# A change to a kernel

A Trainium2 kernel in raw Bass. Each change is traced through the code before it is run; then its result is given, and at the end why.

## The inputs

From the reference program:

~~~python
kernel_name = 'mk_xattn_ffn_d1_seqx_r8_75fbd6'
~~~

The reference program's inputs, by name, type and shape:

~~~text
x: float32 [2, 512, 128]
ctx_1024: float32 [2, 154, 128]
L0_xattn_ln_m_g: float32 [128]
L0_xattn_ln_m_b: float32 [128]
L0_xattn_ln_l_g: float32 [128]
L0_xattn_ln_l_b: float32 [128]
L0_xattn_Wq: float32 [128, 1024]
L0_xattn_Wkv: float32 [128, 2048]
L0_xattn_Wout: float32 [1024, 128]
L0_ffn_Wg: float32 [128, 8]
L0_ffn_W1: float32 [8, 128, 256]
L0_ffn_b1: float32 [8, 256]
L0_ffn_W2: float32 [8, 256, 128]
L0_ffn_b2: float32 [8, 128]
~~~

## The kernel

This version passes the check below. Parts that the changes do not touch are left out, as marked.

~~~python
from contextlib import ExitStack
import concourse.bass as bass
from concourse import mybir
F32 = mybir.dt.float32
F32R = mybir.dt.float32r
ALU = mybir.AluOpType
ACT = mybir.ActivationFunctionType
AX = mybir.AxisListType
P = 128
B, N, D = 2, 512, 128
M = 154
H, HD = 16, 64
PAIRS = H // 2
STEPS = PAIRS * B
J = N + M
# ... lines 16 to 21 stand in the diff
HC = HID // P
EPS = 1e-5
SCALE = HD ** -0.5
GROUPS = KT // 2
UNITS = 6
TURN = 32
RING = 8
# ... lines 29 to 47 stand in the diff
            return stack.enter_context(nc.sbuf_tensor(name, shape, dt))
        def ps(name, shape):
            return stack.enter_context(nc.psum_tensor(name, shape, F32))
        def sem(name):
            return stack.enter_context(nc.semaphore(name))
        x_tok = sb("x_tok", [P, B, QT, D])
        acc = x_tok
        ctx_tok = sb("ctx_tok", [CP, B, CT, D])
        rows = sb("rows", [E * HC + 4, P])
        cols = sb("cols", [P, E * HC + 4])
        ident = sb("ident", [P, P])
# ... lines 59 to 65 left out
        moments = sb("moments", [P, B, QT + CT, 2])
        var_eps = sb("var_eps", [P, B, QT + CT])
        rstd = sb("rstd", [P, B, QT + CT])
        normed = sb("normed", [P, B, QT + CT, D])
        kv_t = sb("kv_t", [P, B, J])
        kv_hi = sb("kv_hi", [P, B, J], F32R)
# ... lines 72 to 74 left out
        wqk_lo = sb("wqk_lo", [P, 2, 2, P], F32R)
        wv_raw = sb("wv_raw", [P, 2 * P])
        wv_hi = sb("wv_hi", [P, 2, 2 * P], F32R)
# ... lines 78 to 84 stand in the diff
        probs = sb("probs", [P, RING, 2, N])
        psum_acc = sb("psum_acc", [P, 2, 2, N])
        recips = sb("recips", [P, 2, N])
        o_t = sb("o_t", [P, B, PAIRS, N])
        wout_sb = sb("wout_sb", [P, PAIRS, D])
# ... lines 90 to 110 left out
        sc = ps("sc", [P, 2, 2, N])
        mx = ps("mx", [P, 2, N])
        pj = ps("pj", [P, N])
        o_ps = ps("o_ps", [P, N])
        first_k = [sc[:, 0, half, :] for half in range(2)]
        x1_ps = [mx[:, 0, :], o_ps[:, :]]
# ... lines 117 to 129 left out
        cols_ready = sem("cols_ready")
# ... lines 131 to 133 left out
        rstd_ready = sem("rstd_ready")
        normed_ready = sem("normed_ready")
        normed1_ready = sem("normed1_ready")
        norm_turned = sem("norm_turned")
        kv_ready = sem("kv_ready")
        kv_hi_ready = sem("kv_hi_ready")
        kv_lo_ready = sem("kv_lo_ready")
        wqk_hi_ready = sem("wqk_hi_ready")
        wqk_split = sem("wqk_split")
        wqk0_hi_ready = sem("wqk0_hi_ready")
        wqk0_split = sem("wqk0_split")
        wv0_hi_ready = sem("wv0_hi_ready")
        wv0_split = sem("wv0_split")
        wv_hi_ready = sem("wv_hi_ready")
        wv_split = sem("wv_split")
        q_ready = sem("q_ready")
        k_ready = sem("k_ready")
        v_ready = sem("v_ready")
        q_hi_done = sem("q_hi_done")
        q_lo_done = sem("q_lo_done")
        k_hi_done = sem("k_hi_done")
        k_lo_done = sem("k_lo_done")
        v_copied = sem("v_copied")
        mx_ready = sem("mx_ready")
        max_done = sem("max_done")
        neg_ready = sem("neg_ready")
        neg_turned = sem("neg_turned")
        row_done = sem("row_done")
# ... lines 162 to 167 left out
        sum_copied = sem("sum_copied")
        recip_done = sem("recip_done")
        o_norm = sem("o_norm")
        out_proj = sem("out_proj")
        x1_ready = sem("x1_ready")
# ... lines 173 to 176 left out
        x2_hi = sem("x2_hi")
        x2_lo = sem("x2_lo")
        logits_ready = sem("logits_ready")
        gate_sub = sem("gate_sub")
        gate_exp = sem("gate_exp")
        score_ready = sem("score_ready")
        score_turned = sem("score_turned")
        score_copied = sem("score_copied")
# ... lines 185 to 188 left out
        y_ready = sem("y_ready")
        acc_v = sem("acc_v")
        stored = sem("stored")
        block = stack.enter_context(nc.Block())
# ... lines 193 to 202 stand in the diff
                sp.dma_start(x_tok[:, b], x[b].rearrange("(t p) d -> p t d", p=P)).then_inc(x_in[b], 16)
                if b == 0:
                    sp.dma_start(ctx_tok[:, :, :, :].rearrange("p b t d -> p (b t) d"),
                                 ctx_in.rearrange("b (t p) d -> p (b t) d", p=CP)).then_inc(ctx_loaded, 16)
            sp.dma_start(rows[0:E * HC, :], b1.rearrange("e (c p) -> (e c) p", p=P)).then_inc(rows_loaded, 16)
# ... lines 208 to 228 left out
            sp.dma_start(w2_sb[:, :, :], w2.rearrange("e (c p) d -> p (e c) d", p=P)).then_inc(tail_loaded, 16)
            sp.dma_start(wg_sb[:, :], wg).then_inc(tail_loaded, 16)
            sp.dma_start(b2_sb[:, :], b2).then_inc(tail_loaded, 16)
            for e in range(2):
                load_w1(e)
# ... lines 234 to 247 stand in the diff
                pe.matmul(out_ap, st_hi, mv_hi, start=True, stop=False)
                pe.matmul(out_ap, st_hi, mv_lo, start=False, stop=False)
                return pe.matmul(out_ap, st_lo, mv_hi, start=False, stop=True)
            def project_q(n, bank=pj):
                b, w = batch_of(n), pair_of(n) % 2
                three(bank[:, :], wqk_hi[:, w, 0, :], wqk_lo[:, w, 0, :], kv_hi[:, b, 0:N], kv_lo[:, b, 0:N]) \
                    .then_inc(q_ready, 1)
            def project_k(n, half, bank=pj):
# ... lines 256 to 270 stand in the diff
                pe.wait_ge(k_hi_done, 2 * n + (1 if u < QT else 2))
                tiles = [u] if u < QT else [2 * (u - QT), 2 * (u - QT) + 1]
# ... lines 273 to 285 stand in the diff
                    pe.wait_ge(q_lo_done, s + 1)
                    pe.wait_ge(k_lo_done, 2 * (s + 1))
                e = s * KT + kt
                if e >= 2:
                    pe.wait_ge(exp_done, e - 1)
                at = slice(kt * KP, (kt + 1) * KP)
                for k_part, q_part in ((0, 0), (0, 1), (1, 0)):
                    for h in range(2):
                        r = slice(h * HD, (h + 1) * HD)
                        pe.matmul(sc[0:KP, kt % 2, h, :], k_pair[r, s % QKB, k_part, at],
                                  q_pair[r, s % QKB, q_part, :], start=(k_part + q_part == 0), stop=False)
            def shift(s, g):
                if g == 0:
                    pe.wait_ge(row_done, s + 1)
                for n in range(4):
                    r = slice(n * TURN, (n + 1) * TURN)
                    mm = pe.matmul(sc[0:KP, n // 2, n % 2, :], ones_r[r, :], max_row[r, s % 2, :],
# ... lines 303 to 319 stand in the diff
                pe.wait_ge(added, (KT - 1) * (s + 1))
                for h in range(2):
                    mm = pe.matmul(bank[h * HD:(h + 1) * HD, :], ones[0:KP, :], psum_acc[0:KP, s % 2, h, :],
                                   start=True, stop=True)
                mm.then_inc(sum_ready, 1)
            pe.wait_ge(consts, 1)
            pe.wait_ge(rows_loaded, 16 * 5)
# ... lines 327 to 335 stand in the diff
                        at = slice((n - QT) * CP, (n - QT + 1) * CP)
                        mm = pe.transpose(bank[:, 1, at], normed[0:CP, b, n, :], ident[0:CP, 0:CP])
                    if n in (QT - 1, QT + CT - 1):
                        mm.then_inc(norm_turned, 1)
            turn_inputs(0, mx)
            pe.wait_ge(kv_lo_ready, 1)
            pe.wait_ge(wqk0_split, 1)
            project_q(0)
            project_k(0, 0, first_k[0])
# ... lines 345 to 417 stand in the diff
                        pe.wait_ge(v_copied, v_count(*v_thirds(s, 0)))
# ... lines 419 to 424 stand in the diff
                pv(s, 1)
# ... lines 426 to 437 stand in the diff
                if made:
                    lead(s + 2, 1)
                shift(s, 2)
                if made:
                    if s >= 1:
                        pe.wait_ge(sum_copied, s)
                    else:
                        pe.wait_ge(k_lo_done, 2 * (s + 2) + 1)
# ... lines 446 to 467 stand in the diff
                    pe.wait_ge(sum_copied, STEPS - 1)
                for t in range(QT):
                    mm = pe.transpose(pj[:, t * P:(t + 1) * P], normed[:, b, t, :], ident[:, :])
                mm.then_inc(x2_turned, 1)
# ... lines 472 to 485 stand in the diff
            def bias_term(b):
                pe.wait_ge(score_copied, b + 1)
                pe.wait_ge(x2_lo, b + 1)
                for t in range(QT):
                    mm = pe.matmul(pj[:, t * P:(t + 1) * P], score_t[:, b, t * P:(t + 1) * P],
# ... lines 491 to 505 left out
            def expert_out(g):
                e = g % E
                if g >= 2:
                    pe.wait_ge(acc_v, QT * (g - 1))
                else:
                    pe.wait_ge(gate_sub if g else x1_ready, 1)
# ... lines 512 to 548 stand in the diff
        def _(act):
            act.dma_start(wqk_raw[:, 0, 0], wq_pair[:, 0]).then_inc(wqk_loaded[0], 16)
# ... lines 551 to 554 left out
            def q_high(n):
                act.wait_ge(q_ready, n + 1)
                act.activation(q_pair[:, n % QKB, 0, :], pj[:, :], ACT.Copy, scale=SCALE).then_inc(q_hi_done, 1)
            def k_high(n, half, bank=pj):
# ... lines 559 to 567 stand in the diff
                act.wait_ge(shifted, s * GROUPS + kt // 2 + 1)
                if e >= RING:
                    act.wait_ge(pv_done, e - RING + 1)
                    r = e - RING
                    act.wait_ge(added, (KT - 1) * (r // KT) + max(r % KT, 1))
                act.activation(probs[0:KP, e % RING, :, :], sc[0:KP, kt % 2, :, :], ACT.Exp).then_inc(exp_done, 1)
            def copy_output(s):
                act.wait_ge(pv_done, KT * (s + 1))
                act.copy(o_t[:, batch_of(s), pair_of(s), :], o_ps[:, :]).then_inc(o_copied, 1)
# ... lines 577 to 585 left out
            def inputs_high(b):
                for i, at in enumerate([slice(0, N), slice(N, J)]):
                    act.wait_ge(kv_ready, 2 * b + i + 1)
                    act.copy(kv_hi[:, b, at], kv_t[:, b, at]).then_inc(kv_hi_ready, 1)
            inputs_high(0)
            q_high(0)
            k_high(0, 0, first_k[0])
# ... lines 593 to 615 stand in the diff
                if made:
                    q_high(s + 2)
                exponent(s, 1)
                if s >= 1:
                    copy_output(s - 1)
# ... lines 621 to 625 left out
                if made:
                    k_high(s + 2, 0)
                exponent(s, 3)
                if s >= 1:
                    copy_sum(s - 1)
                exponent(s, 4)
# ... lines 632 to 645 stand in the diff
                    act.wait_ge(y_ready, (n - FR) // HC + 1)
                act.activation(relu_ring[:, n % FR, :], hid_ps[:, n % 4, :], ACT.Relu,
                               bias=cols[:, n % (E * HC):n % (E * HC) + 1]).then_inc(relu_done, 1)
            def copy_scores(b):
# ... lines 650 to 655 stand in the diff
                for c in range(HC):
# ... lines 657 to 667 stand in the diff
            own = [0]
            def chained(op):
# ... lines 670 to 679 left out
            def apply_norm(b, tiles):
                for n, tile in tiles:
                    r = tile.shape[0]
                    dve.tensor_scalar(normed[0:r, b, n, :], tile, moments[0:r, b, n, 0:1],
                                      rstd[0:r, b, n:n + 1], ALU.subtract, ALU.mult).then_inc(normed_ready, 1)
            def q_low(n):
                dve.wait_ge(q_hi_done, n + 1)
                dve.scalar_tensor_tensor(q_pair[:, n % QKB, 1, :], pj[:, :], SCALE,
                                         q_pair[:, n % QKB, 0, :].bitcast(F32),
                                         ALU.mult, ALU.subtract).then_inc(q_lo_done, 1)
            def k_low(n, half, bank=pj):
                dve.wait_ge(k_hi_done, 2 * n + half + 1)
# ... lines 692 to 708 stand in the diff
                for copy in range(2):
                    dve.tensor_reduce(neg_max[:, copy, :, 0:QT], part_max[:, :, :, :].rearrange("p a h t -> p h t a"),
                                      AX.X, ALU.min).then_inc(neg_ready, 1)
# ... lines 712 to 718 stand in the diff
                dve.wait_ge(exp_done, e + 1)
                dve.wait_ge(added, (KT - 1) * s + kt - 1)
                dve.tensor_tensor(psum_acc[0:KP, s % 2, :, :], psum_acc[0:KP, s % 2, :, :],
                                  probs[0:KP, e % RING, :, :], ALU.add).then_inc(added, 1)
            def reciprocal(s, c):
                dve.wait_ge(sum_copied, s + 1)
                at = recips[:, s % 2, c * P:(c + 1) * P]
                dve.reciprocal(at, at).then_inc(recip_done, 1)
            chained(dve.memset(moments[:, :, :, :], 1.0))
            dve.memset(neg_max[:, :, :, :], 0.0)
            def input_tiles(b):
                return [(t, x_tok[:, b, t, :]) for t in range(QT)] + \
                       [(QT + t, ctx_tok[:, b, t, :]) for t in range(CT)]
# ... lines 732 to 750 left out
            inputs_gained(0, mx)
            dve.wait_ge(wqk0_hi_ready, 1)
            dve.tensor_tensor(wqk_lo[:, 0, :, :], wqk_raw[:, 0, :, :], wqk_hi[:, 0, :, :].bitcast(F32),
                              ALU.subtract).then_inc(wqk0_split, 1)
            for i, at in enumerate([slice(0, N), slice(N, J)]):
# ... lines 756 to 808 stand in the diff
            def x1_and_moments(b, bank):
                dve.wait_ge(out_proj, b + 1)
                dve.tensor_tensor(acc[:, b].rearrange("p t d -> p (t d)"), bank,
                                  x_tok[:, b].rearrange("p t d -> p (t d)"), ALU.add).then_inc(x1_ready, 1)
                dve.wait_ge(x1_ready, b + 1)
# ... lines 814 to 816 left out
            def norm_x1(b):
                dve.wait_ge(rstd_ready, B + b + 1)
                apply_norm(b, [(t, acc[:, b, t, :]) for t in range(QT)])
# ... lines 820 to 829 left out
            def gate_end(b):
# ... lines 831 to 845 left out
                chained(dve.scalar_tensor_tensor(g_top[:, b], g_rank[:, b], float(TOPK), g_prob[:, b],
                                                 ALU.is_lt, ALU.mult))
                chained(dve.tensor_reduce(g_tsum[:, b, :], g_top[:, b], AX.X, ALU.add))
                chained(dve.reciprocal(g_trec[:, b, :], g_tsum[:, b, :]))
                dve.tensor_tensor(score[:, b], g_top[:, b],
                                  g_trec[:, b, :].unsqueeze(2).to_broadcast([P, QT, E]), ALU.mult) \
# ... lines 852 to 857 stand in the diff
            def add_expert(g):
                b, e = g // E, g % E
# ... lines 860 to 889 stand in the diff
        def _(pool):
            pool.memset(ident[:, :], 0.0).then_inc(setup_p, 1)
# ... lines 892 to 903 left out
            def split_qk(p):
# ... lines 905 to 909 left out
                pool.tensor_tensor(wqk_lo[:, p % 2, :, :], wqk_raw[:, p % 2, :, :],
                                   wqk_hi[:, p % 2, :, :].bitcast(F32), ALU.subtract).then_inc(wqk_split, 1)
            for b in range(B):
                pool.wait_ge(var_ready, 2 * (b + 1))
                pool.tensor_tensor(rstd[:, b, :], var_eps[:, b, :], half_power[:, :], ALU.pow) \
# ... lines 915 to 929 stand in the diff
                                   ALU.subtract).then_inc(kv_lo_ready, 1)
# ... lines 931 to 937 stand in the diff
                                   ALU.subtract).then_inc(wv_split, 1)
            def split_w1(e):
# ... lines 940 to 944 left out
            def gather(s, kt):
                e = s * KT + kt
                pool.wait_ge(exp_done, e + 1)
                if kt == 1:
                    if s >= 2:
                        pool.wait_ge(sum_ready, s - 1)
                    first = probs[0:KP, (e - 1) % RING, :, :]
                else:
                    pool.wait_ge(added, (KT - 1) * s + kt - 1)
                    first = psum_acc[0:KP, s % 2, :, :]
                pool.tensor_tensor(psum_acc[0:KP, s % 2, :, :], first, probs[0:KP, e % RING, :, :], ALU.add) \
                    .then_inc(added, 1)
            def normalise(s):
                pool.wait_ge(o_copied, s + 1)
                pool.wait_ge(recip_done, RC * (s + 1))
# ... lines 960 to 973 stand in the diff
                    normalise(s - 2)
# ... lines 975 to 982 stand in the diff
                    normalise(STEPS - 1)
                pool.wait_ge(var_ready, 2 * B + b + 1)
                pool.tensor_tensor(rstd[:, b, 0:QT], var_eps[:, b, 0:QT], half_power[:, 0:QT], ALU.pow) \
                    .then_inc(rstd_ready, 1)
# ... lines 987 to 1004 left out
~~~

## The check

Each version is built for the chip and then run in the instruction-level simulator with its race detector on. The run must end, and the outputs must be finite and agree with the reference within bounds. A version can fail by a data race, a semaphore race, a deadlock, NaN or inf, wrong values, a read of memory that it has not written, or a refusal by the build. The simulator fills memory that was never written with NaN and refuses most reads of bytes that still belong to an earlier tile.

## Change 1, to the kernel above

~~~diff
--- before.py
+++ after.py
@@ -16,6 +16,8 @@
 QT = N // P
 KT = 6
 KP = J // KT
+KW = 4 * KP
+KR = J - KW
 CT = 2
 CP = M // CT
 E, HID, TOPK = 8, 256, 2
@@ -29,19 +31,20 @@
 QKB = 3
 RC = 4
 FR = 6
+NORMED0 = 2 * QT + CT
 def pair_of(s):
     return 2 * (s // 4) + s % 2
 def batch_of(s):
     return s // 2 % 2
 def v_thirds(s, sub):
-    j, b = s // 4 + 1, batch_of(s)
-    if j >= PAIRS // 2 or sub == 2:
+    n = s // 2 + 1
+    if n >= STEPS // 2 or sub == 2:
         return None
     if s % 2 == 0:
-        return j, b, sub
-    return (j, b, 2) if sub == 1 else None
-def v_count(j, b, third):
-    return (j * B + b) * 3 + third + 1
+        return n, sub
+    return (n, 2) if sub == 1 else None
+def v_count(n, third):
+    return n * 3 + third + 1
 def xattn_moe(nc, x, ctx_in, g_m, b_m, g_l, b_l, wq, wkv, wout, wg, w1, b1, w2, b2, out):
     with ExitStack() as stack:
         def sb(name, shape, dt=F32):
@@ -78,7 +81,7 @@
         wv_lo = sb("wv_lo", [P, 2, 2 * P], F32R)
         q_pair = sb("q_pair", [P, QKB, 2, N], F32R)
         k_pair = sb("k_pair", [P, QKB, 2, J], F32R)
-        v_sb = sb("v_sb", [P, 2, B, KT, 2 * P])
+        v_sb = sb("v_sb", [P, 2, KT, 2 * P])
         part_max = sb("part_max", [P, 2, 2, QT])
         neg_max = sb("neg_max", [P, 2, 2, TURN])
         max_row = sb("max_row", [P, 2, N], F32R)
@@ -193,10 +196,12 @@
         wq_pair = wq.rearrange("d (r c) -> d r c", c=P)
         wkv_pair = wkv.rearrange("d (r c) -> d r c", c=P)
         wkv_two = wkv.rearrange("d (r c) -> d r c", c=2 * P)
+        def y_ps(g, t):
+            return sc[:, 0, 0, :] if g == B * E - 1 and t >= 2 else mx[:, g % 2, :]
         def k_cols(part):
-            return slice(N, J) if part else slice(0, N)
+            return slice(KW, J) if part else slice(0, KW)
         def k_width(part):
-            return J - N if part else N
+            return KR if part else KW
         @block.sync
         def _(sp):
             for b in range(B):
@@ -234,14 +239,17 @@
             for s in range(STEPS):
                 if s % 4 < 2 and pair_of(s) + 2 < PAIRS:
                     load_qk(pair_of(s) + 2)
-                if s % 4 == 1 and s // 4 + 2 < PAIRS // 2:
+                if s % 4 == 2 and s // 4 + 2 < PAIRS // 2:
                     load_v(s // 4 + 2)
                 if s >= 4 and s - 2 < E:
                     load_w1(s - 2)
-            for b in range(B):
-                sp.wait_ge(acc_v, QT * E * (b + 1))
-                sp.dma_start(out[b].rearrange("(t p) d -> p t d", p=P), acc[:, b]).then_inc(stored, 16)
-            sp.wait_ge(stored, 16 * B)
+            sp.wait_ge(acc_v, QT * E)
+            sp.dma_start(out[0].rearrange("(t p) d -> p t d", p=P), acc[:, 0]).then_inc(stored, 16)
+            for t in range(0, QT, 2):
+                sp.wait_ge(acc_v, QT * (B * E - 1) + t + 2)
+                sp.dma_start(out[1].rearrange("(t p) d -> p t d", p=P)[:, t:t + 2], acc[:, 1, t:t + 2]) \
+                  .then_inc(stored, 16)
+            sp.wait_ge(stored, 16 * 3)
         @block.tensor
         def _(pe):
             def three(out_ap, st_hi, st_lo, mv_hi, mv_lo):
@@ -256,15 +264,16 @@
                 b, w = batch_of(n), pair_of(n) % 2
                 three(bank[:, 0:k_width(half)], wqk_hi[:, w, 1, :], wqk_lo[:, w, 1, :], kv_hi[:, b, k_cols(half)],
                       kv_lo[:, b, k_cols(half)]).then_inc(k_ready, 1)
-            def project_v(j, b, third, bank=pj):
+            def project_v(n, third, bank=pj):
+                b, w = n % B, n // B % 2
                 for i in range(2):
                     kt = third * 2 + i
                     at = slice(kt * KP, (kt + 1) * KP)
                     mm = three(bank[0:KP, i * 2 * P:(i + 1) * 2 * P], kv_hi[:, b, at], kv_lo[:, b, at],
-                               wv_hi[:, j % 2, :], wv_lo[:, j % 2, :])
+                               wv_hi[:, w, :], wv_lo[:, w, :])
                 mm.then_inc(v_ready, 1)
-            def lead(n, u):
-                if n * UNITS + u > 0:
+            def lead(n, u, banks=mx):
+                if n * UNITS + u > 0 and banks is mx:
                     pe.wait_ge(max_done, n * UNITS + u)
                 if u == 0:
                     pe.wait_ge(q_hi_done, n + 1)
@@ -273,13 +282,13 @@
                 for i, t in enumerate(tiles):
                     for h in range(2):
                         r = slice(h * HD, (h + 1) * HD)
-                        to = mx[:, h, :] if u < QT else mx[:, h, i * M:(i + 1) * M]
+                        to = banks[:, h, 0:KW] if u < QT else banks[:, h, i * KR:(i + 1) * KR]
                         mm = pe.matmul(to, q_pair[r, n % QKB, 0, t * P:(t + 1) * P],
                                        k_pair[r, n % QKB, 0, k_cols(u >= QT)], start=True, stop=True)
                 mm.then_inc(mx_ready, 1)
             def turn_max(n):
                 pe.wait_ge(neg_ready, 2 * (n + 1))
-                pe.transpose(pj[:, 0:P], neg_max[:, :, :, :].rearrange("p a h c -> p (a h c)"), ident[:, :]) \
+                pe.transpose(mx[:, 0, 0:P], neg_max[:, :, :, :].rearrange("p a h c -> p (a h c)"), ident[:, :]) \
                   .then_inc(neg_turned, 1)
             def dots(s, kt):
                 if kt == 0:
@@ -303,17 +312,16 @@
                                    start=False, stop=True)
                 mm.then_inc(shifted, 1)
             def pv(s, kt):
-                p, b = pair_of(s), batch_of(s)
-                j = p // 2
+                p = pair_of(s)
                 if kt == 0:
-                    pe.wait_ge(v_copied, v_count(j, b, 2))
+                    pe.wait_ge(v_copied, v_count(s // 2, 2))
                     if s >= 1:
                         pe.wait_ge(o_copied, s)
                 e = s * KT + kt
                 pe.wait_ge(exp_done, e + 1)
                 for h in range(2):
                     at = (p % 2) * P + h * HD
-                    mm = pe.matmul(o_ps[h * HD:(h + 1) * HD, :], v_sb[0:KP, j % 2, b, kt, at:at + HD],
+                    mm = pe.matmul(o_ps[h * HD:(h + 1) * HD, :], v_sb[0:KP, s // 2 % 2, kt, at:at + HD],
                                    probs[0:KP, e % RING, h, :], start=(kt == 0), stop=(kt == KT - 1))
                 mm.then_inc(pv_done, 1)
             def total(s, bank=pj):
@@ -327,9 +335,13 @@
             pe.transpose(o_ps[:, 0:E * HC + 4], rows[:, :], ident[0:E * HC + 4, 0:E * HC + 4]) \
               .then_inc(cols_turned, 1)
             def turn_inputs(b, bank):
-                normalised = normed1_ready if b else normed_ready
                 for n in range(QT + CT):
-                    pe.wait_ge(normalised, n + 1)
+                    if b == 0:
+                        pe.wait_ge(normed_ready, n + 1)
+                    elif n < QT:
+                        pe.wait_ge(normed_ready, QT + CT + n + 1)
+                    else:
+                        pe.wait_ge(normed1_ready, n - QT + 1)
                     if n < QT:
                         mm = pe.transpose(bank[:, 0, n * P:(n + 1) * P], normed[:, b, n, :], ident[:, :])
                     else:
@@ -345,73 +357,76 @@
             pe.wait_ge(kv_lo_ready, 2)
             project_k(0, 1, first_k[1])
             lead(0, 0)
-            turn_inputs(1, sc[:, 1])
-            pe.wait_ge(cols_ready, 1)
-            pe.wait_ge(wv0_split, 1)
-            project_v(0, 0, 0, o_ps)
-            lead(0, 1)
+            lead(0, 1, sc[:, 1])
+            pe.wait_ge(max_done, 1)
+            lead(0, 2)
             pe.wait_ge(q_lo_done, 1)
             pe.wait_ge(wqk_split, 1)
             project_q(1)
-            lead(0, 2)
-            pe.wait_ge(k_lo_done, 1)
-            project_k(1, 0, first_k[0])
-            lead(0, 3)
+            pe.wait_ge(max_done, 2)
+            lead(0, 3, sc[:, 1])
+            pe.wait_ge(cols_ready, 1)
+            pe.wait_ge(wv0_split, 1)
+            project_v(0, 0, o_ps)
             pe.wait_ge(k_lo_done, 2)
-            project_k(1, 1, first_k[1])
+            turn_inputs(1, sc[:, 0])
+            pe.wait_ge(max_done, 3)
+            lead(0, 4)
             pe.wait_ge(v_copied, 1)
-            project_v(0, 0, 1, o_ps)
-            lead(0, 4)
+            project_v(0, 1, o_ps)
+            pe.wait_ge(max_done, 4)
+            lead(0, 5, sc[:, 1])
+            pe.wait_ge(v_copied, 2)
+            project_v(0, 2, o_ps)
+            pe.wait_ge(kv_ready, 2 * B)
+            dots(0, 0)
+            pe.wait_ge(max_done, 5)
+            project_k(1, 1, mx[:, 1])
+            pe.wait_ge(v_copied, 3)
+            project_k(1, 0, o_ps)
+            turn_max(0)
+            pe.wait_ge(max_done, 6)
+            dots(0, 1)
+            shift(0, 0)
+            pe.wait_ge(k_lo_done, 4)
+            lead(1, 0)
+            pe.wait_ge(kv_lo_ready, 2 * B)
             pe.wait_ge(q_lo_done, 2)
-            project_v(0, 0, 2, pj)
-            lead(0, 5)
-            pe.wait_ge(v_copied, 2)
-            pe.wait_ge(kv_lo_ready, 2 * B)
-            project_v(0, 1, 0, o_ps)
-            pe.wait_ge(v_copied, 3)
-            turn_max(0)
-            lead(1, 0)
-            pe.wait_ge(v_copied, 4)
-            project_v(0, 1, 1, o_ps)
+            project_q(2)
             lead(1, 1)
-            pe.wait_ge(v_copied, 5)
-            project_v(0, 1, 2, o_ps)
-            pe.wait_ge(kv_ready, 2 * B)
-            pe.wait_ge(k_lo_done, 4)
-            for s in range(STEPS):
-                nxt, made = s + 1 < STEPS, s + 2 < STEPS
-                if nxt:
+            pe.wait_ge(q_lo_done, 3)
+            project_v(1, 0)
+            lead(1, 2)
+            for s in range(STEPS - 1):
+                made = s + 2 < STEPS
+                if s >= 1:
                     lead(s + 1, 2)
-                dots(s, 0)
-                dots(s, 1)
-                if nxt:
+                    dots(s, 0)
+                    dots(s, 1)
                     lead(s + 1, 3)
-                shift(s, 0)
-                if made:
-                    if s % 4 in (2, 3):
-                        pe.wait_ge(wqk_split, pair_of(s + 2))
-                    pe.wait_ge(row_done, s + 1)
-                    project_q(s + 2)
-                if s >= 1:
+                    shift(s, 0)
+                    if made:
+                        if s % 4 in (2, 3):
+                            pe.wait_ge(wqk_split, pair_of(s + 2))
+                        pe.wait_ge(k_lo_done, 2 * (s + 2))
+                        project_q(s + 2)
                     pv(s - 1, 4)
                     pv(s - 1, 5)
-                if v_thirds(s, 0):
-                    if s % 4 == 0:
-                        pe.wait_ge(wv_split, s // 4 + 1)
-                    pe.wait_ge(q_lo_done, s + 3)
-                    project_v(*v_thirds(s, 0))
-                if nxt:
-                    lead(s + 1, 4)
+                    if v_thirds(s, 0):
+                        if s % 4 == 2:
+                            pe.wait_ge(wv_split, s // 4 + 1)
+                        pe.wait_ge(q_lo_done, s + 3)
+                        project_v(*v_thirds(s, 0))
+                lead(s + 1, 4 if s >= 1 else 3)
                 dots(s, 2)
                 dots(s, 3)
-                if nxt:
-                    lead(s + 1, 5)
+                lead(s + 1, 5 if s >= 1 else 4)
                 shift(s, 1)
                 if v_thirds(s, 1):
                     if s >= 1:
                         pe.wait_ge(o_copied, s)
                     else:
-                        pe.wait_ge(v_copied, 6)
+                        pe.wait_ge(k_lo_done, 4)
                     project_v(*v_thirds(s, 1), o_ps)
                 if made:
                     if v_thirds(s, 0):
@@ -419,6 +434,10 @@
                     else:
                         pe.wait_ge(q_lo_done, s + 3)
                     project_k(s + 2, 0)
+                if s == 0:
+                    lead(1, 5)
+                if s >= 1:
+                    turn_max(s + 1)
                 if v_thirds(s, 1):
                     pe.wait_ge(v_copied, v_count(*v_thirds(s, 1)))
                 pv(s, 0)
@@ -426,12 +445,11 @@
                 if s >= 1:
                     if made:
                         pe.wait_ge(k_lo_done, 2 * (s + 2) + 1)
-                    else:
-                        pe.wait_ge(row_done, s + 1)
                     total(s - 1)
-                if s == STEPS - 1:
-                    break
+                else:
+                    turn_max(s + 1)
                 if made:
+                    pe.wait_ge(row_done, s + 2)
                     lead(s + 2, 0)
                 dots(s, 4)
                 dots(s, 5)
@@ -446,22 +464,17 @@
                     project_k(s + 2, 1)
                 pv(s, 2)
                 pv(s, 3)
-                if made:
-                    pe.wait_ge(k_lo_done, 2 * (s + 3))
-                else:
-                    pe.wait_ge(sum_copied, s)
-                turn_max(s + 1)
             def out_project(b, bank, tiles):
                 for t in tiles:
                     for r in range(PAIRS):
-                        if t == 0 and r == PAIRS - 1:
-                            pe.wait_ge(o_norm, STEPS if b else STEPS - 2)
+                        if t == 0 and r >= PAIRS - 2:
+                            pe.wait_ge(o_norm, (STEPS if b else STEPS - 2) - (PAIRS - 1 - r))
                         mm = pe.matmul(bank[:, t * P:(t + 1) * P], o_t[:, b, r, t * P:(t + 1) * P],
                                        wout_sb[:, r, :], start=(r == 0), stop=(r == PAIRS - 1))
                 if t == QT - 1:
                     mm.then_inc(out_proj, 1)
             def turn_x2(b):
-                pe.wait_ge(normed_ready, QT + CT + QT * (b + 1))
+                pe.wait_ge(normed_ready, NORMED0 + QT * (b + 1))
                 if b:
                     pe.wait_ge(acc_ready, 1)
                 else:
@@ -472,14 +485,14 @@
             def logits(b):
                 pe.wait_ge(x2_copied, b + 1)
                 if b:
-                    pe.wait_ge(x1_ready, 2)
+                    pe.wait_ge(score_copied, 1)
                 for t in range(QT):
                     mm = pe.matmul(logits_ps[b][:, t * E:(t + 1) * E], kv_t[:, b, t * P:(t + 1) * P], wg_sb[:, :],
                                    start=True, stop=True)
                 mm.then_inc(logits_ready, 1)
             def turn_scores(b):
                 pe.wait_ge(score_ready, b + 1)
-                pe.wait_ge(gate_sub if b else sum_copied, 2 if b else STEPS)
+                pe.wait_ge(gate_sub if b else x1_ready, 2)
                 for t in range(QT):
                     mm = pe.transpose(o_ps[0:E, t * P:(t + 1) * P], score[:, b, t, :], ident[:, :])
                 mm.then_inc(score_turned, 1)
@@ -512,37 +525,54 @@
                 pe.wait_ge(relu_done, HC * (g + 1))
                 for t in range(QT):
                     for c in range(HC):
-                        mm = pe.matmul(mx[:, g % 2, t * P:(t + 1) * P],
+                        mm = pe.matmul(y_ps(g, t)[:, t * P:(t + 1) * P],
                                        relu_ring[:, (g * HC + c) % FR, t * P:(t + 1) * P],
                                        w2_sb[:, e * HC + c, :], start=(c == 0), stop=(c == HC - 1))
+                    if g == B * E - 1 and t == 1:
+                        mm.then_inc(y_ready, 1)
                 mm.then_inc(y_ready, 1)
+            s = STEPS - 1
+            dots(s, 0)
+            dots(s, 1)
+            shift(s, 0)
+            pv(s - 1, 4)
+            pv(s - 1, 5)
+            dots(s, 2)
+            dots(s, 3)
+            shift(s, 1)
             pe.wait_ge(tail_loaded, 16 * 4)
-            pe.wait_ge(max_done, UNITS * STEPS)
+            pe.wait_ge(row_done, STEPS)
             out_project(0, x1_ps[0], range(QT))
-            dots(STEPS - 1, 4)
-            dots(STEPS - 1, 5)
-            shift(STEPS - 1, 2)
-            for kt in range(2, KT):
-                pv(STEPS - 1, kt)
+            pv(s, 0)
+            pv(s, 1)
+            pe.wait_ge(sum_copied, s - 1)
+            total(s - 1)
+            dots(s, 4)
+            dots(s, 5)
+            shift(s, 2)
+            pv(s, 2)
+            pv(s, 3)
             turn_x2(0)
+            pv(s, 4)
+            pv(s, 5)
             logits(0)
             for g in range(B * E):
                 hidden(g)
                 if g == 0:
                     pe.wait_ge(o_copied, STEPS)
-                    total(STEPS - 1, o_ps)
-                if g % E == 1:
-                    turn_scores(g // E)
+                    total(s, o_ps)
                 if g >= 1:
                     expert_out(g - 1)
-                if g % E == 1:
+                if g == 2:
+                    pe.wait_ge(sum_copied, STEPS)
+                    out_project(1, x1_ps[1], range(QT))
+                if g % E == 3:
+                    turn_scores(g // E)
+                if g % E == 4:
                     bias_term(g // E)
-                if g == 2:
-                    pe.wait_ge(score_copied, 1)
-                    out_project(1, x1_ps[1], range(QT))
-                if g == 5:
+                if g == 6:
                     turn_x2(1)
-                if g == 6:
+                if g == 7:
                     logits(1)
             expert_out(B * E - 1)
         @block.scalar
@@ -559,9 +589,9 @@
                 act.wait_ge(k_ready, 2 * n + half + 1)
                 act.copy(k_pair[:, n % QKB, 0, k_cols(half)], bank[:, 0:k_width(half)]) \
                    .then_inc(k_hi_done, 1)
-            def copy_v(j, b, third, bank=pj):
-                act.wait_ge(v_ready, v_count(j, b, third))
-                act.copy(v_sb[0:KP, j % 2, b, third * 2:third * 2 + 2].rearrange("p k c -> p (k c)"),
+            def copy_v(n, third, bank=pj):
+                act.wait_ge(v_ready, v_count(n, third))
+                act.copy(v_sb[0:KP, n % 2, third * 2:third * 2 + 2].rearrange("p k c -> p (k c)"),
                          bank[0:KP, :]).then_inc(v_copied, 1)
             def exponent(s, kt):
                 e = s * KT + kt
@@ -593,23 +623,21 @@
             k_high(0, 1, first_k[1])
             act.wait_ge(wv_loaded, 16)
             act.copy(wv_hi[:, 0, :], wv_raw[:, :]).then_inc(wv0_hi_ready, 1)
+            q_high(1)
+            copy_v(0, 0, o_ps)
             g = E * HC
             act.wait_ge(norm_turned, 3)
-            act.activation(kv_t[:, 1, 0:N], sc[:, 1, 0, :], ACT.Identity, bias=cols[:, g + 1:g + 2],
+            act.activation(kv_t[:, 1, 0:N], sc[:, 0, 0, :], ACT.Identity, bias=cols[:, g + 1:g + 2],
                            scale=cols[:, g:g + 1]).then_inc(kv_ready, 1)
             act.wait_ge(norm_turned, 4)
-            act.activation(kv_t[:, 1, N:J], sc[:, 1, 1, 0:M], ACT.Identity, bias=cols[:, g + 3:g + 4],
+            act.activation(kv_t[:, 1, N:J], sc[:, 0, 1, 0:M], ACT.Identity, bias=cols[:, g + 3:g + 4],
                            scale=cols[:, g + 2:g + 3]).then_inc(kv_ready, 1)
-            copy_v(0, 0, 0, o_ps)
+            copy_v(0, 1, o_ps)
             inputs_high(1)
-            q_high(1)
-            k_high(1, 0, first_k[0])
-            k_high(1, 1, first_k[1])
-            copy_v(0, 0, 1, o_ps)
-            copy_v(0, 0, 2, pj)
-            copy_v(0, 1, 0, o_ps)
-            copy_v(0, 1, 1, o_ps)
-            copy_v(0, 1, 2, o_ps)
+            copy_v(0, 2, o_ps)
+            act.wait_ge(k_ready, 4)
+            act.copy(k_pair[:, 1, 0, k_cols(1)], mx[:, 1, 0:KR]).then_inc(k_hi_done, 1)
+            act.copy(k_pair[:, 1, 0, k_cols(0)], o_ps[:, 0:KW]).then_inc(k_hi_done, 1)
             for s in range(STEPS):
                 made = s + 2 < STEPS
                 exponent(s, 0)
@@ -632,14 +660,14 @@
                 if made:
                     k_high(s + 2, 1)
                 exponent(s, 5)
-            copy_output(STEPS - 1)
             def gate_exp_of(b):
                 act.wait_ge(gate_sub, b + 1)
                 act.activation(g_exp[:, b], g_sub[:, b], ACT.Exp).then_inc(gate_exp, 1)
             def copy_x2(b):
                 act.wait_ge(x2_turned, b + 1)
+                act.copy(kv_hi[:, b, 0:N], pj[:, :]).then_inc(x2_hi, 1)
+                act.wait_ge(x2_lo, b + 1)
                 act.copy(kv_t[:, b, 0:N], pj[:, :]).then_inc(x2_copied, 1)
-                act.copy(kv_hi[:, b, 0:N], pj[:, :]).then_inc(x2_hi, 1)
             def relu(n):
                 act.wait_ge(hid_ready, n + 1)
                 if n >= FR:
@@ -650,6 +678,7 @@
                 act.wait_ge(score_turned, b + 1)
                 act.copy(score_t[:, b, :], o_ps[0:E, :]).then_inc(score_copied, 1)
             copy_x2(0)
+            copy_output(STEPS - 1)
             gate_exp_of(0)
             act.wait_ge(added, (KT - 1) * (STEPS - 1) + 1)
             for g in range(B * E):
@@ -657,11 +686,11 @@
                     relu(g * HC + c)
                 if g == 0:
                     copy_sum(STEPS - 1, o_ps)
-                if g % E == 1:
+                if g % E == 4:
                     copy_scores(g // E)
-                if g == 5:
+                if g == 6:
                     copy_x2(1)
-                if g == 6:
+                if g == 7:
                     gate_exp_of(1)
         @block.vector
         def _(dve):
@@ -692,17 +721,17 @@
                 at = k_cols(half)
                 dve.tensor_tensor(k_pair[:, n % QKB, 1, at], bank[:, 0:k_width(half)],
                                   k_pair[:, n % QKB, 0, at].bitcast(F32), ALU.subtract).then_inc(k_lo_done, 1)
-            def reduce_max(n, u):
+            def reduce_max(n, u, banks=mx):
                 dve.wait_ge(mx_ready, n * UNITS + u + 1)
                 if u == 0 and n >= 1:
                     dve.wait_ge(neg_ready, 2 * n)
                 if u < QT:
-                    dve.tensor_reduce(part_max[:, 0, :, u], mx[:, :, :], AX.X, ALU.max, negate=True) \
+                    dve.tensor_reduce(part_max[:, 0, :, u], banks[:, :, 0:KW], AX.X, ALU.max, negate=True) \
                        .then_inc(max_done, 1)
                 else:
                     t = 2 * (u - QT)
                     dve.tensor_reduce(part_max[:, 1, :, t:t + 2],
-                                      mx[:, :, 0:2 * M].rearrange("p h (t m) -> p h t m", m=M), AX.X, ALU.max,
+                                      banks[:, :, 0:2 * KR].rearrange("p h (t m) -> p h t m", m=KR), AX.X, ALU.max,
                                       negate=True).then_inc(max_done, 1)
             def join_max(n):
                 dve.wait_ge(max_done, UNITS * (n + 1))
@@ -712,7 +741,7 @@
             def spread_max(n):
                 dve.wait_ge(neg_turned, n + 1)
                 dve.tensor_tensor(max_row[:, n % 2, :].rearrange("p (t c) -> p t c", t=QT),
-                                  pj[:, 0:P].unsqueeze(1).to_broadcast([P, QT, P]),
+                                  mx[:, 0, 0:P].unsqueeze(1).to_broadcast([P, QT, P]),
                                   sel[:, :].unsqueeze(2).to_broadcast([P, QT, P]), ALU.mult).then_inc(row_done, 1)
             def gather(s, kt):
                 e = s * KT + kt
@@ -756,53 +785,59 @@
                 dve.wait_ge(kv_hi_ready, i + 1)
                 dve.tensor_tensor(kv_lo[:, 0, at], kv_t[:, 0, at], kv_hi[:, 0, at].bitcast(F32),
                                   ALU.subtract).then_inc(kv_lo_ready, 1)
+            dve.wait_ge(rstd_ready, 2)
+            apply_norm(1, input_tiles(1)[0:QT])
             reduce_max(0, 0)
             q_low(0)
-            dve.wait_ge(wv0_hi_ready, 1)
-            dve.tensor_tensor(wv_lo[:, 0, :], wv_raw[:, :], wv_hi[:, 0, :].bitcast(F32),
-                              ALU.subtract).then_inc(wv0_split, 1)
-            reduce_max(0, 1)
+            reduce_max(0, 1, sc[:, 1])
             k_low(0, 0, first_k[0])
+            k_low(0, 1, first_k[1])
             reduce_max(0, 2)
-            k_low(0, 1, first_k[1])
-            reduce_max(0, 3)
-            q_low(1)
+            reduce_max(0, 3, sc[:, 1])
             reduce_max(0, 4)
-            reduce_max(0, 5)
+            reduce_max(0, 5, sc[:, 1])
             join_max(0)
-            k_low(1, 0, first_k[0])
             dve.wait_ge(sel_ready, 1)
             spread_max(0)
-            reduce_max(1, 0)
-            k_low(1, 1, first_k[1])
-            reduce_max(1, 1)
-            for s in range(STEPS):
-                nxt, made = s + 1 < STEPS, s + 2 < STEPS
-                if nxt:
+            dve.wait_ge(k_hi_done, 4)
+            dve.tensor_tensor(k_pair[:, 1, 1, k_cols(1)], mx[:, 1, 0:KR], k_pair[:, 1, 0, k_cols(1)].bitcast(F32),
+                              ALU.subtract).then_inc(k_lo_done, 1)
+            q_low(1)
+            dve.tensor_tensor(k_pair[:, 1, 1, k_cols(0)], o_ps[:, 0:KW], k_pair[:, 1, 0, k_cols(0)].bitcast(F32),
+                              ALU.subtract).then_inc(k_lo_done, 1)
+            for u in range(2):
+                reduce_max(1, u)
+            for s in range(STEPS - 1):
+                made = s + 2 < STEPS
+                if s >= 1:
                     reduce_max(s + 1, 2)
                     reduce_max(s + 1, 3)
                 if made:
                     q_low(s + 2)
                 if s >= 2:
+                    reciprocal(s - 2, 1)
                     reciprocal(s - 2, 2)
-                if nxt:
-                    reduce_max(s + 1, 4)
-                    reduce_max(s + 1, 5)
-                    join_max(s + 1)
-                if made:
+                if s == 0:
+                    reduce_max(1, 2)
+                    reduce_max(1, 3)
+                reduce_max(s + 1, 4)
+                if s == 0:
                     k_low(s + 2, 0)
+                reduce_max(s + 1, 5)
+                join_max(s + 1)
+                if made and s >= 1:
+                    k_low(s + 2, 0)
+                spread_max(s + 1)
                 if s >= 2:
                     reciprocal(s - 2, 3)
-                if s == STEPS - 1:
-                    break
                 if made:
                     reduce_max(s + 2, 0)
                     reduce_max(s + 2, 1)
                     k_low(s + 2, 1)
                 if s >= 1:
                     reciprocal(s - 1, 0)
-                    reciprocal(s - 1, 1)
-                spread_max(s + 1)
+            for c in range(1, RC):
+                reciprocal(STEPS - 3, c)
             for c in range(RC):
                 reciprocal(STEPS - 2, c)
             gather(STEPS - 1, 3)
@@ -852,6 +887,7 @@
                    .then_inc(score_ready, 1)
             def add_bias(b):
                 dve.wait_ge(bias_ready, b + 1)
+                dve.wait_ge(acc_v, QT * (E * b + 3))
                 dve.tensor_tensor(acc[:, b].rearrange("p t d -> p (t d)"), pj[:, :],
                                   acc[:, b].rearrange("p t d -> p (t d)"), ALU.add).then_inc(acc_ready, 1)
                 dve.wait_ge(acc_ready, b + 1)
@@ -860,30 +896,34 @@
                 dve.wait_ge(y_ready, g + 1)
                 if e >= 1:
                     dve.wait_ge(acc_v, QT * g)
+                else:
+                    dve.wait_ge(score_ready, b + 1)
                 for t in range(QT):
-                    dve.scalar_tensor_tensor(acc[:, b, t, :], mx[:, g % 2, t * P:(t + 1) * P],
+                    if g == B * E - 1 and t == 2:
+                        dve.wait_ge(y_ready, g + 2)
+                    dve.scalar_tensor_tensor(acc[:, b, t, :], y_ps(g, t)[:, t * P:(t + 1) * P],
                                              score[:, b, t, e:e + 1], acc[:, b, t, :], ALU.mult, ALU.add) \
                        .then_inc(acc_v, 1)
             x1_and_moments(0, x1_ps[0])
+            norm_x1(0)
             gather(STEPS - 1, 4)
-            norm_x1(0)
             gather(STEPS - 1, 5)
             split_x2(0)
             gate_start(0)
-            gate_end(0)
             for c in range(RC):
                 reciprocal(STEPS - 1, c)
+            gate_end(0)
             for g in range(B * E):
-                if g % E == 0:
+                add_expert(g)
+                if g % E == 2:
                     add_bias(g // E)
-                add_expert(g)
                 if g == 1:
                     x1_and_moments(1, x1_ps[1])
                 if g == 2:
                     norm_x1(1)
-                if g == 4:
+                if g == 5:
                     split_x2(1)
-                if g == 5:
+                if g == 6:
                     gate_start(1)
                     gate_end(1)
         @block.gpsimd
@@ -915,15 +955,16 @@
                     .then_inc(rstd_ready, 1)
             split_qk(1)
             pool.wait_ge(rstd_ready, B)
-            for n in range(QT + CT):
-                tile = x_tok[:, 1, n, :] if n < QT else ctx_tok[:, 1, n - QT, :]
-                r = tile.shape[0]
-                pool.tensor_scalar(normed[0:r, 1, n, :], tile, moments[0:r, 1, n, 0:1],
-                                   rstd[0:r, 1, n:n + 1], ALU.subtract, ALU.mult).then_inc(normed1_ready, 1)
+            for n in range(QT, QT + CT):
+                pool.tensor_scalar(normed[0:CP, 1, n, :], ctx_tok[:, 1, n - QT, :], moments[0:CP, 1, n, 0:1],
+                                   rstd[0:CP, 1, n:n + 1], ALU.subtract, ALU.mult).then_inc(normed1_ready, 1)
             pool.wait_ge(consts, 3)
             pool.tensor_tensor(sel4[:, 0:2, :], sel4[:, 0:2, :], sel4[:, 2:4, :], ALU.add).then_inc(setup_p, 1)
             pool.wait_ge(setup_p, 5)
             pool.tensor_tensor(sel[:, :], sel4[:, 0, :], sel4[:, 1, :], ALU.add).then_inc(sel_ready, 1)
+            pool.wait_ge(wv0_hi_ready, 1)
+            pool.tensor_tensor(wv_lo[:, 0, :], wv_raw[:, :], wv_hi[:, 0, :].bitcast(F32), ALU.subtract) \
+                .then_inc(wv0_split, 1)
             for i, at in enumerate([slice(0, N), slice(N, J)]):
                 pool.wait_ge(kv_hi_ready, 2 + i + 1)
                 pool.tensor_tensor(kv_lo[:, 1, at], kv_t[:, 1, at], kv_hi[:, 1, at].bitcast(F32),
@@ -931,7 +972,7 @@
             def split_v(j):
                 pool.wait_ge(wv_loaded, 16 * (j + 1))
                 if j >= 2:
-                    pool.wait_ge(v_copied, v_count(j - 2, 1, 2))
+                    pool.wait_ge(v_copied, v_count(2 * j - 3, 2))
                 pool.tensor_copy(wv_hi[:, j % 2, :], wv_raw[:, :]).then_inc(wv_hi_ready, 1)
                 pool.wait_ge(wv_hi_ready, j)
                 pool.tensor_tensor(wv_lo[:, j % 2, :], wv_raw[:, :], wv_hi[:, j % 2, :].bitcast(F32),
@@ -960,14 +1001,12 @@
                 o = o_t[:, batch_of(s), pair_of(s), :]
                 pool.tensor_tensor(o, o, recips[:, s % 2, :], ALU.mult).then_inc(o_norm, 1)
             split_v(1)
-            for s in range(STEPS):
+            for s in range(STEPS - 1):
                 gather(s, 1)
                 gather(s, 2)
-                if s == STEPS - 1:
-                    break
                 if s % 4 in (1, 2) and s // 4 + 1 < PAIRS // 2:
                     split_qk(2 * (s // 4) + 2 + (s % 4 == 2))
-                if s % 4 == 1 and s // 4 + 2 < PAIRS // 2:
+                if s % 4 == 3 and s // 4 + 2 < PAIRS // 2:
                     split_v(s // 4 + 2)
                 gather(s, 3)
                 if s >= 2:
@@ -975,8 +1014,11 @@
                 gather(s, 4)
                 if s >= 4 and s - 4 < E:
                     split_w1(s - 4)
+                if s == STEPS - 2:
+                    normalise(s - 1)
                 gather(s, 5)
-            normalise(STEPS - 3)
+            gather(STEPS - 1, 1)
+            gather(STEPS - 1, 2)
             normalise(STEPS - 2)
             for b in range(B):
                 if b:
~~~

### Trace

1. Hunks in order.
- Constants: `KW = 444`, `KR = 222`, `NORMED0 = 10`; `v_thirds` and `v_count` are indexed by `n = s // 2 + 1`; `v_sb` loses its batch dim.
- `y_ps` sends tiles 2, 3 of the last expert to `sc[:, 0, 0, :]`; K halves become 444/222.
- SP: `load_v` moves to `s % 4 == 2`; the output goes in three stores.
- PE: `lead` takes `banks`; `turn_max` writes `mx[:, 0, 0:P]`; new prologue using `sc[:, 1]`, `sc[:, 0]`, `mx[:, 1]`, `o_ps`; loop to `STEPS - 1`; tail reordered.
- ACT: prologue reordered; K of step 1 copied by hand, half 1 first; `copy_x2` reordered.
- DVE: `apply_norm(1)` added; prologue and loop reordered; `spread_max` reads `mx`; `add_bias` after `add_expert`.
- Pool: takes `wv0_split`; `split_v` moves to `s % 4 == 3`; `normalise` moved.

2. Shapes. `KP = 666 // 6 = 111`. `banks[:, h, 0:444]` and `2 * KR = 444` both fit the 512 columns of a bank. SBUF shrinks. All new PSUM readers are ACT or DVE; the pool's new operands are SBUF. Legal.

3. `normed_ready` counts. `apply_norm(0)` gives 1..6, the new `apply_norm(1, ...[0:QT])` gives 7..10. `turn_inputs(1)` waits 7..10 and `normed1_ready` 1..2. `turn_x2(b)` waits 14 and 18. Counts agree.

4. `mx_ready` and `max_done` in the prologue. PE issues `lead(0, 0..5)` on mx, sc[:,1], mx, sc[:,1], mx, sc[:,1]; DVE reduces in the same banks and order. `lead(0, 2)` waits `max_done` 2, `lead(0, 3, sc[:, 1])` is preceded by `max_done` 2, `lead(0, 5, sc[:, 1])` by 4, `dots(0, 1)` by 6. `lead(0, 4)` waits `k_hi_done` 2. Each bank reuse is covered.

5. `sc[:, 0]`. `k_low(0, ·)` reads `first_k`; `turn_inputs(1, sc[:, 0])` follows `pe.wait_ge(k_lo_done, 2)`. `dots(0, 0)` follows `kv_ready` 4, raised by ACT's two reads of those banks. Ordered.

6. `pj` at `project_q(1)`: preceded by `q_lo_done` 1. `q_low(1)` waits `q_hi_done` 2; `project_q(2)` waits `q_lo_done` 2. Ordered.

7. `mx[:, 1]` as K bank. `project_k(1, 1, mx[:, 1])` follows `max_done` 5, the last read of mx (`reduce_max(0, 4)`). `k_ready` becomes 3, then 4 with `project_k(1, 0, o_ps)` after `v_copied` 3. ACT waits `k_ready` 4 and copies both; DVE waits `k_hi_done` 4. Ordered.

8. `turn_max(0)` writes `mx[:, 0]` after `neg_ready` 2, which follows `join_max(0)` and `max_done` 6. `shift(0, 0)` waits `row_done` 1, so `lead(1, 0)` writes `mx[:, 0]` after `spread_max(0)` has read it, and `mx[:, 1]` after `k_lo_done` 4. Ordered.

9. Does `lead(1, 0)` with `k_hi_done` 3 read an uncopied half? Count 3 is now half 1, but `pe.wait_ge(k_lo_done, 4)` precedes it and that implies `k_hi_done` 4. Closed.

10. Progress through the end of the prologue. PE order: `lead(1, 0)` (`mx_ready` 7), wait `q_lo_done` 2, `project_q(2)` (`q_ready` 3), `lead(1, 1)` needing `max_done` 7, then wait `q_lo_done` 3, `project_v(1, 0)`, `lead(1, 2)` needing `max_done` 8. DVE: `reduce_max(1, 0)`, `reduce_max(1, 1)`, then `q_low(2)` needing `q_hi_done` 3. ACT: `exponent(0, 0)` needs `shifted` 1, already given; `q_high(2)` follows. No cycle. `project_v(1, 0)` needs `kv_lo[:, 1]`, covered by `kv_lo_ready` 4, and `wv` slot `1 // 2 % 2 = 0`.

11. Trip s = 0. PE `lead(1, 3)` waits `max_done` 9, `dots(0, 2)`, `dots(0, 3)` wait `exp_done` 1, 2; `lead(1, 4)` waits 10; `shift(0, 1)`; `project_v(1, 1, o_ps)` after `k_lo_done` 4, the DVE read of `o_ps`; then `v_copied` 4 and `project_k(2, 0)`. The ACT `copy_v` calls of the loop sit in left-out lines 621 to 625. DVE: `reduce_max(1, 4)`, `k_low(2, 0)`, `reduce_max(1, 5)`; PE issues `project_k(2, 0)` before `lead(1, 5)`; ACT's `k_high(2, 0)` comes before `exponent(0, 3)` and needs only `k_ready` 5. `turn_max(1)` follows `pv(0, 1)`; `lead(2, 0)` waits `row_done` 2. The order meshes.

12. Trips s ≥ 1, `pj` users: `project_q(s + 2)` after `k_lo_done` 2(s+2), the low half of `project_k(s + 1, 1)`; `project_v` third 0 after `q_lo_done` s+3; `project_k(s + 2, 0)` after `v_copied`; `total(s - 1)` after `k_lo_done` 2(s+2)+1; `project_k(s + 2, 1)` after `sum_copied` s. At s = 14, `made` is false and `v_thirds` is None (n = 8). The `row_done` wait is gone. The previous `pj` use is `project_k(15, 1)` in trip 13, read by `k_low(15, 1)` (`k_lo_done` 32). Before `total(13)` PE passes `turn_max(15)` waiting `neg_ready` 32, raised by `join_max(15)`, later on DVE than `k_low(15, 1)`. The Trainium skill, PSUM — Partial Sum Buffer, states the DVE queue is strict FIFO; `join_max` also sits behind semaphore waits on later reductions. Ordered through that queue.

13. `v_sb` slots. `project_v(n)` thirds run in trips 2n−2 and 2n−1 into slot n % 2; slot readers are `pv` of steps 2n−4, 2n−3. Third 0 in trip 2n−2 is issued after `pv(2n−3, 5)`, so `v_ready` covers them. Batch `n % B` equals `batch_of(s)` for `s // 2 = n`. Weights: n = 2 at s = 2 waits `wv_split` 1; n = 4 at s = 6 waits 2, given by `split_v(2)` in pool trip 3 after `v_copied` 6 and `load_v(2)` at SP s = 2. `wv_raw` for `load_v(1)` is now read by pool's `wv0_split`; the wait in `load_v` is left out.

14. Tail. `out_project(0)` on `mx[:, 0]` after `row_done` 16. It waits `o_norm` 13, then 14; pool gives `normalise(12)` and `normalise(13)` in trip 14. `normalise(13)` needs `recip_done` 56: DVE post-loop `reciprocal(13, 1..3)`, with `sum_copied` 14 from trip 14. It sits behind `gather(14, 4)`, needing `exp_done` 89, available. `exponent(15, ·)` waits on `added` of step 14: e = 93 needs 71, fine. No cycle.

15. `total(14)` waits `sum_copied` 14 and `added` 75. `turn_x2(0)` waits `sum_copied` 15. `copy_x2(0)` waits `x2_lo` 1, from `split_x2(0)` on DVE behind `gather(15, 5)`, which needs `exp_done` 96, issued on ACT earlier. `pv(15, 4..5)` need nothing from it. No cycle.

16. Expert loop. PE at g = 2: `out_project(1)` on `o_ps` after `sum_copied` 16; `turn_scores(0)` after `x1_ready` 2; `bias_term(0)` at g = 4 needs `score_copied` 1. ACT runs `copy_scores(0)` after `relu` of g = 4, whose `hidden(4)` precedes on PE. DVE: `add_bias(0)` after `add_expert(2)` blocks until `bias_term(0)`, which follows `expert_out(3)` needing `acc_v` 8: met. `bias_term` writes `pj` with waits on `score_copied` and `x2_lo` only. The last reader of `pj` is now the `kv_t` copy raising `x2_copied`; `logits(b)` waited on it earlier on PE. `turn_x2(1)` waits `acc_ready` 1. `turn_scores(1)` writes `o_ps` after `gate_sub` 2, as `logits_ps` is left out. `add_expert(3)` follows `acc_ready`. The last expert's `sc[:, 0, 0]` against `hid_ps` follows `relu_done` 32. Stores wait `acc_v` 32, 62, 64.

17. No printed line gives a certain fault. The riskiest new accesses are `total(13)` on `pj`, closed through `neg_ready` 32 and DVE order, and `lead(s + 2, 0)` on `mx[:, 0]`, closed by `pe.wait_ge(row_done, s + 2)`. The version is expected to pass, with a race as the residual risk.

Verdict before the run: it passes the check (chance of passing: 62 in 100).

### Result

The version passed the check. It also gave the right result on a Trainium2 chip.

## Why change 1 passed

A near version failed with a data race:

~~~text
RaceCondition: Single-core race (core 0)
READ(o_t) without proper synchronization with prior op WRITE(o_t) which is Pool instruction #145, but this READ is only synchronized with Pool instructions through #141.
Prior Instruction I-4638 :  PL TensorTensor wait:S[recip_done]>=52 out=[dt.float32@o_t_set+3072:[[8192, 128], [1, 512]]] in=[dt.float32@o_t_set+3072:[[8192, 128], [1, 512]], dt.float32@recips_set:[[1024, 128], [1, 512]]] op=AluOpType.mult  update:S[o_norm]++1
[cut]
~~~

From that version to this one:

~~~diff
--- before.py
+++ after.py
@@ -197,4 +197,6 @@
         wkv_pair = wkv.rearrange("d (r c) -> d r c", c=P)
         wkv_two = wkv.rearrange("d (r c) -> d r c", c=2 * P)
+        def y_ps(g, t):
+            return sc[:, 0, 0, :] if g == B * E - 1 and t >= 2 else mx[:, g % 2, :]
         def k_cols(part):
             return slice(KW, J) if part else slice(0, KW)
@@ -466,6 +468,6 @@
                 for t in tiles:
                     for r in range(PAIRS):
-                        if t == 0 and r == PAIRS - 1:
-                            pe.wait_ge(o_norm, STEPS if b else STEPS - 2)
+                        if t == 0 and r >= PAIRS - 2:
+                            pe.wait_ge(o_norm, (STEPS if b else STEPS - 2) - (PAIRS - 1 - r))
                         mm = pe.matmul(bank[:, t * P:(t + 1) * P], o_t[:, b, r, t * P:(t + 1) * P],
                                        wout_sb[:, r, :], start=(r == 0), stop=(r == PAIRS - 1))
@@ -524,8 +526,8 @@
                 for t in range(QT):
                     for c in range(HC):
-                        mm = pe.matmul(mx[:, g % 2, t * P:(t + 1) * P],
+                        mm = pe.matmul(y_ps(g, t)[:, t * P:(t + 1) * P],
                                        relu_ring[:, (g * HC + c) % FR, t * P:(t + 1) * P],
                                        w2_sb[:, e * HC + c, :], start=(c == 0), stop=(c == HC - 1))
-                    if g == B * E - 1 and t < QT - 1:
+                    if g == B * E - 1 and t == 1:
                         mm.then_inc(y_ready, 1)
                 mm.then_inc(y_ready, 1)
@@ -895,8 +897,10 @@
                 if e >= 1:
                     dve.wait_ge(acc_v, QT * g)
+                else:
+                    dve.wait_ge(score_ready, b + 1)
                 for t in range(QT):
-                    if g == B * E - 1 and t >= 1:
-                        dve.wait_ge(y_ready, g + 1 + t)
-                    dve.scalar_tensor_tensor(acc[:, b, t, :], mx[:, g % 2, t * P:(t + 1) * P],
+                    if g == B * E - 1 and t == 2:
+                        dve.wait_ge(y_ready, g + 2)
+                    dve.scalar_tensor_tensor(acc[:, b, t, :], y_ps(g, t)[:, t * P:(t + 1) * P],
                                              score[:, b, t, e:e + 1], acc[:, b, t, :], ALU.mult, ALU.add) \
                        .then_inc(acc_v, 1)
~~~

The weakest place is the tail's `out_project(0, x1_ps[0], range(QT))`. The change moves it up on PE, ahead of `pv(s, 0)` and `total(s - 1)` of step 15. It reads `o_t[:, 0, r, ...]`, which the pool rewrites in place in `normalise`. Batch 0 gets pair 6 from step 12 and pair 7 from step 13.

The message prints the write; the reading instruction is cut, and `out_project` is the only printed reader of `o_t` on another engine. The prior write waits `recip_done` ≥ 52 = `RC * 13`, so it is `normalise(12)`. Its offset 3072 = 6 × 512 is `o_t[:, 0, 6, :]`. The near version still has `if t == 0 and r == PAIRS - 1`, so it waits `o_norm` 14 only before r = 7, and the matmul for r = 6 reads with nothing ordering it after that write. This version has `r >= PAIRS - 2` with count `(STEPS - 2) - (PAIRS - 1 - r)`: 13 before r = 6, 14 before r = 7.

The rule: a read on one engine needs a wait that covers the other engine's write. The message states it, and the Trainium skill, Trainium Architecture — The Big Picture, says engines synchronize only through semaphores. The earlier kernel had the same single wait. There PE had already issued `total(14)`, whose wait `added` ≥ 75 covers pool's `gather(14, 5)`, issued after `normalise(12)`.

The trace in hindsight. Step 14 decided it: it recorded the `o_norm` waits 13 and 14 and traced them to `normalise(12)` and `normalise(13)`, though only as a check for cycles. Step 17 ranked `total(13)` and `lead(s + 2, 0)` as riskiest and missed this read. Step 12's "`project_k(s + 2, 0)` after `v_copied`" holds only in even trips; in odd trips `v_thirds(s, 0)` is None and the wait is `q_lo_done` s+3. Steps 11, 13 and 16 rested on left-out lines; the pass settles them for the simulator.

To carry over. When a consumer block is moved earlier on its engine, list each slice it reads and check that a wait still covers the last writer of each; an ordering that came from an instruction it used to follow is lost.
